# A change to a kernel

A Trainium2 kernel in raw Bass for eight cores. Each change is traced through the code before it is run; then its result is given, and at the end why.

## The inputs

From the reference program:

~~~python
kernel_name = 'mk_seq_preln_d1_jaxref_1024_c9d103'
def setup_inputs(seed: int = 0):
    np.random.seed(seed)
    _w = jnp.asarray
    def _L0_attn_setup():
        import jax, jax.numpy as jnp
        import numpy as np
        D_MODEL, D_KV, N_HEADS = (1024, 64, 16)
        NUM_BUCKETS, MAX_DIST = (32, 128)
        B, S = (2, 2048)
        def _relative_position_bucket(relative_position, num_buckets=NUM_BUCKETS, max_distance=MAX_DIST):
            nb = num_buckets // 2
            n = -relative_position
            ret = (n < 0).astype(jnp.int32) * nb
            n = jnp.abs(n)
            max_exact = nb // 2
            is_small = n < max_exact
            val_if_large = max_exact + (jnp.log(n.astype(jnp.float32) / max_exact) / np.log(max_distance / max_exact) * (nb - max_exact)).astype(jnp.int32)
            val_if_large = jnp.minimum(val_if_large, nb - 1)
            return ret + jnp.where(is_small, n, val_if_large)
        def compute_bias(rel_emb, qlen, klen):
            ctx = jnp.arange(qlen)[:, None]
            mem = jnp.arange(klen)[None, :]
            rp_bucket = _relative_position_bucket(mem - ctx)
            values = rel_emb[rp_bucket]
            return jnp.transpose(values, (2, 0, 1))[None]
        key = jax.random.key(seed)
        ks = jax.random.split(key, 6)
        sc = 1.0 / np.sqrt(D_MODEL)
        return {'inputs': jax.random.normal(ks[0], (B, S, D_MODEL), jnp.float32), 'Wq': jax.random.normal(ks[1], (D_MODEL, N_HEADS * D_KV), jnp.float32) * sc, 'Wk': jax.random.normal(ks[2], (D_MODEL, N_HEADS * D_KV), jnp.float32) * sc, 'Wv': jax.random.normal(ks[3], (D_MODEL, N_HEADS * D_KV), jnp.float32) * sc, 'Wo': jax.random.normal(ks[4], (N_HEADS * D_KV, D_MODEL), jnp.float32) * sc, 'rel_emb': jax.random.normal(ks[5], (NUM_BUCKETS, N_HEADS), jnp.float32)}
    _L0_attn_in = _L0_attn_setup()
    def _L0_ffn_setup():
        import jax, jax.numpy as jnp
        import numpy as np
        EMBED_DIM = 1024
        HIDDEN = 4 * EMBED_DIM
        BATCH, SEQ = (4, 4096)
        EPS = 1e-05
        def _quant_weight(w):
            s = jnp.clip(jnp.mean(jnp.abs(w)), EPS, None)
            wq = jnp.clip(jnp.round(w / s), -1.0, 1.0) * s
            return w + jax.lax.stop_gradient(wq - w)
        def _quant_act(x):
            scale = 127.0 / jnp.clip(jnp.max(jnp.abs(x), axis=-1, keepdims=True), EPS, None)
            xq = jnp.clip(jnp.round(x * scale), -128.0, 127.0) / scale
            return x + jax.lax.stop_gradient(xq - x)
        def _bitlinear(x, w):
            return jnp.einsum('bsi,oi->bso', _quant_act(x), _quant_weight(w))
        key = jax.random.key(seed)
        k1, k2, k3 = jax.random.split(key, 3)
        x = jax.random.normal(k1, (BATCH, SEQ, EMBED_DIM), dtype=jnp.float32)
        w1 = jax.random.normal(k2, (HIDDEN, EMBED_DIM), dtype=jnp.float32) * (1.0 / np.sqrt(EMBED_DIM))
        w2 = jax.random.normal(k3, (EMBED_DIM, HIDDEN), dtype=jnp.float32) * (1.0 / np.sqrt(HIDDEN))
        return {'x': x, 'w1': w1, 'w2': w2}
    _L0_ffn_in = _L0_ffn_setup()
    _d = {
        "L0_attn_inputs": _L0_attn_in["inputs"],
        "L0_attn_Wq": _L0_attn_in["Wq"],
        "L0_attn_Wk": _L0_attn_in["Wk"],
        "L0_attn_Wv": _L0_attn_in["Wv"],
        "L0_attn_Wo": _L0_attn_in["Wo"],
        "L0_attn_rel_emb": _L0_attn_in["rel_emb"],
        "L0_ffn_w1": _L0_ffn_in["w1"],
        "L0_ffn_w2": _L0_ffn_in["w2"],
    }
    _x0 = _d["L0_attn_inputs"]
    _d["L0_attn_inputs"] = jax.random.normal(jax.random.fold_in(jax.random.key(seed), 1), (16, 2048, 1024), dtype=_x0.dtype)
    del _x0
    return _d
~~~

## The kernel

This version passes the check below. Parts that the changes do not touch are left out, as marked.

~~~python
import contextlib
import numpy as np
import concourse.bass as bass
import concourse.mybir as mybir
from concourse.bass_utils import run_bass_kernel_spmd
F32 = mybir.dt.float32
BF16 = mybir.dt.bfloat16
FP8 = mybir.dt.float8e4
I32 = mybir.dt.int32
AF = mybir.ActivationFunctionType
ALU = mybir.AluOpType
AX = mybir.AxisListType
B_TOTAL, S_LEN, D = 16, 2048, 1024
N_HEADS, D_KV = 16, 64
HID = 4096
N_CORES = 8
B_CORE = B_TOTAL // N_CORES
TOK = B_CORE * S_LEN
NT = S_LEN // 128
EPS = 1e-5
SHIFT = 40.0
NUM_BUCKETS, MAX_DIST = 32, 128
HP = N_HEADS // 2
FAR = 90
WIN = 308
GN = 448
VW = 65
UNITS = HP * 4 * NT
LAG = 3
NEW = 7
MAGIC = 12582912.0
RSQRT_SEED = float(0x5F3759DF)
# ... lines 33 to 45 left out
def host_constants():
    bt = _bucket_table()
    gsel = np.zeros((NUM_BUCKETS, GN), dtype=np.float32)
    i = np.arange(GN)
    gsel[bt[217 - i + 2048], i] = 1.0
    jmat = np.zeros((128, 128), dtype=np.float32)
    jmat[np.arange(128), 127 - np.arange(128)] = 1.0
    return {"gsel_c": gsel, "jmat_c": jmat}
def unit_of(i):
    return i // 64, (i // 16) % 4, i % 16
def near_window(qg, kt):
    lo = 128 * kt - FAR - 512 * qg
    a, e = max(lo, 0), min(lo + WIN, 512)
    return (a, e, a - lo) if a < e else None
def left_columns(qg, kt):
    return min(max(128 * kt - 512 * qg, 0), 512)
NEAR_COUNT = [0]
# ... lines 63 to 65 left out
N_NEAR = NEAR_COUNT[-1]
def is_near(i):
    return NEAR_COUNT[i + 1] > NEAR_COUNT[i]
def pv_step(u):
    return u + LAG + {0: 2, 1: 1, 2: 1}.get(u % 16, 0)
N_STEPS = UNITS + LAG
PV_AT = [[] for _ in range(N_STEPS)]
for _u in range(UNITS):
    PV_AT[pv_step(_u)].append(_u)
N_CH = 64
W_STEPS = [i for i in range(10, UNITS) if not is_near(i)][:3 * N_CH + 7]
W_SUM = {s: c for c, s in enumerate(W_STEPS[:N_CH])}
W_TOTAL = W_STEPS[N_CH]
W_THR = W_STEPS[N_CH + 6]
W_NEG = {s: c for c, s in enumerate(W_STEPS[N_CH + 7::2])}
W_OUT = {s: c for c, s in enumerate(W_STEPS[N_CH + 8::2])}
EVICT_AT = {16 * q + 17: q for q in range(32)}
RECIP_AT = {16 * q + 22: q for q in range(32)}
BCAST_AT = {16 * q + 24: q for q in range(32)}
NORM_AT = {16 * q + 30: q for q in range(32)}
def build_nc():
    nc = bass.Bass("TRN2", target_bir_lowering=False)
    x_in = nc.dram_tensor("x_in", [TOK, D], F32, kind="ExternalInput").ap()
    wqk_in = nc.dram_tensor("wqk_in", [HP, 128, 2048], F32, kind="ExternalInput").ap()
    wv_in = nc.dram_tensor("wv_in", [128, 8, D], F32, kind="ExternalInput").ap()
    wo_in = nc.dram_tensor("wo_in", [128, 8, D], F32, kind="ExternalInput").ap()
    rel_in = nc.dram_tensor("rel_in", [NUM_BUCKETS, N_HEADS], F32, kind="ExternalInput").ap()
    w1t_in = nc.dram_tensor("w1t_in", [D, HID], F32, kind="ExternalInput").ap()
    w2t_in = nc.dram_tensor("w2t_in", [HID, D], F32, kind="ExternalInput").ap()
    gsel_c = nc.dram_tensor("gsel_c", [NUM_BUCKETS, GN], F32, kind="ExternalInput").ap()
    jmat_c = nc.dram_tensor("jmat_c", [128, 128], F32, kind="ExternalInput").ap()
    y_out = nc.dram_tensor("y_out", [TOK, D], F32, kind="ExternalOutput").ap()
    def dram(name, shape, dt):
        return nc.dram_tensor(name, shape, dt, kind="Internal").ap()
    g_dram = dram("g_dram", [N_HEADS, GN], F32)
    tab_dram = dram("tab_dram", [128, N_HEADS * WIN], BF16)
    w1q_dram = dram("w1q_dram", [D, HID], FP8)
    ln1_dram = dram("ln1_dram", [TOK, D], BF16)
    rec_dram = dram("rec_dram", [2, 1024], F32)
    wtot_dram = dram("wtot_dram", [256], F32)
    x1_dram = dram("x1_dram", [TOK, D], F32)
    xq_dram = dram("xq_dram", [TOK, D], BF16)
    hq_dram = dram("hq_dram", [TOK, HID], BF16)
    es = contextlib.ExitStack()
    with es:
        def sem(name):
            return es.enter_context(nc.semaphore(name))
        def sb(name, shape, dt, stack=es):
            return stack.enter_context(nc.sbuf_tensor(name, shape, dt))[:]
        farcol = sb("farcol", [128, 32], F32)
        farneg = sb("farneg", [128, 32], F32)
        farexp = sb("farexp", [128, 32], F32)
        zeroc = sb("zeroc", [128, 1], F32)
        magicc = sb("magicc", [128, 1], F32)
        lnst = sb("lnst", [128, 12], F32)
        lnmv = sb("lnmv", [128, 2], F32)
        nr_h = sb("nr_h", [128, 1], F32)
        nr_y = sb("nr_y", [128, 1], F32)
# ... lines 124 to 136 left out
        wscale = sb("wscale", [128, 2], F32)
        wthr = sb("wthr", [128, 4], F32)
        wdiv = sb("wdiv", [128, 2], F32)
        den = [sb(f"den{i}", [128, 8], F32) for i in range(2)]
        rec = [sb(f"rec{i}", [128, 8], F32) for i in range(2)]
        with contextlib.ExitStack() as lay:
            w2q = sb("w2q", [128, 32, 1024], FP8, lay)
            ln1T = sb("ln1T", [128, 8, S_LEN], BF16, lay)
            vt = sb("vt", [128, NT, N_HEADS * VW], BF16, lay)
            oT = sb("oT", [128, HP, S_LEN], BF16, lay)
            qT = [sb(f"qT{i}", [128, S_LEN], BF16, lay) for i in range(2)]
            kT = [sb(f"kT{i}", [128, S_LEN], BF16, lay) for i in range(2)]
            wqk = [sb(f"wqk{i}", [128, 2, 8, 128], BF16, lay) for i in range(2)]
# ... lines 150 to 154 left out
            wneg = sb("wneg", [128, 1024], BF16, lay)
# ... lines 156 to 158 left out
            tp = sb("tp", [128, N_HEADS, WIN], F32, lay)
            gst = sb("gst", [N_HEADS, GN], F32, lay)
            gsel = sb("gsel", [NUM_BUCKETS, GN], F32, lay)
            jm = sb("jm", [128, 128], F32, lay)
            rel = sb("rel", [NUM_BUCKETS, N_HEADS], F32, lay)
        with contextlib.ExitStack() as lay:
            sb("pad_w2q", [128, 32, 1024], FP8, lay)
            wo = sb("wo", [128, 8, D], BF16, lay)
            sb("pad_wo", [128, 8, D], BF16, lay)
            w1q = sb("w1q", [128, 8, HID], FP8, lay)
            sb("pad_w1q", [128, 512], FP8, lay)
            xqT = sb("xqT", [128, 8, S_LEN], BF16, lay)
            h = [sb(f"h{i}", [128, HID], BF16, lay) for i in range(2)]
# ... lines 172 to 174 left out
            lnb = [sb(f"lnb{i}", [128, D], BF16, lay) for i in range(2)]
            xr = [sb(f"xr{i}", [128, 512], F32, lay) for i in range(2)]
            z = sb("z", [128, D], F32, lay)
            xq = [sb(f"xq{i}", [128, D], BF16, lay) for i in range(2)]
            xo = [sb(f"xo{i}", [128, D], F32, lay) for i in range(3)]
        with contextlib.ExitStack() as lay:
            sb("pad_w2q2", [128, 32, 1024], FP8, lay)
            sb("pad_ln1T", [128, 8, S_LEN], BF16, lay)
            sb("pad_vt", [128, NT, N_HEADS * VW], BF16, lay)
            wv = sb("wv", [128, 8, D], BF16, lay)
        xl_first = [xl[0], xl[1], hm[0], hm[1], xo[0], xo[1]]
        lnb_first = [hqT[1].rearrange("p j c -> p (j c)")[:, 1024 * i:1024 * (i + 1)]
                     for i in range(4)]
        PS = es.enter_context(nc.psum_tensor("PS", [128, 4096], F32))
        bank = [PS[:, 512 * i:512 * (i + 1)] for i in range(8)]
# ... lines 190 to 195 left out
        tp_mm = sem("tp_mm")
# ... lines 197 to 202 left out
        xl_loaded = [sem(f"xl_loaded{i}") for i in range(2)]
        ln_made = sem("ln_made")
        ln_stored = [sem(f"ln_stored{i}") for i in range(2)]
        ln1T_loaded = [sem(f"ln1T_loaded{i}") for i in range(4)]
        wv_loaded = sem("wv_loaded")
        wo_loaded = sem("wo_loaded")
        wqk_loaded = [sem(f"wqk_loaded{i}") for i in range(2)]
        w1q_loaded = sem("w1q_loaded")
        v_mm = sem("v_mm")
        v_copied = sem("v_copied")
        pj_mm = sem("pj_mm")
        pj_copied = sem("pj_copied")
        sc_mm = sem("sc_mm")
        sc_exp = sem("sc_exp")
        sc_near = sem("sc_near")
        pv_mm = sem("pv_mm")
# ... lines 219 to 225 left out
        wch_used = sem("wch_used")
# ... lines 227 to 229 left out
        w1o_made = sem("w1o_made")
        w1o_stored = [sem(f"w1o_stored{i}") for i in range(2)]
# ... lines 232 to 246 left out
        f2_mm = sem("f2_mm")
# ... lines 248 to 250 left out
        def rows(b, t, n=128):
            return slice(b * S_LEN + 128 * t, b * S_LEN + 128 * t + n)
        def w_chunk(c):
            if c < 32:
                return w1t_in[128 * (c // 4):128 * (c // 4 + 1),
                              1024 * (c % 4):1024 * (c % 4 + 1)]
            return w2t_in[128 * (c - 32):128 * (c - 31), :]
        def w1q_chunk(c):
            return w1q_dram[128 * (c // 4):128 * (c // 4 + 1), 1024 * (c % 4):1024 * (c % 4 + 1)]
        def rec_row(s, p):
            return bass.AP(tensor=rec_dram.tensor, offset=1024 * s, ap=[[0, p], [1, 1024]])
        with nc.Block() as block:
            @block.sync
            def _(SP):
# ... lines 265 to 281 left out
                for b in range(B_CORE):
                    if b == 0:
                        for c in range(2):
                            SP.dma_start(out=wch[c], in_=w_chunk(c)).then_inc(wch_loaded[c], 16)
                    for i in range(N_STEPS):
                        if b == 0 and (i in W_SUM or i in W_OUT):
                            n = W_SUM[i] if i in W_SUM else N_CH + W_OUT[i]
                            SP.wait_ge(wch_used, n + 1)
                            if n + 2 < 2 * N_CH:
                                SP.dma_start(out=wch[n % 2], in_=w_chunk((n + 2) % N_CH)
                                             ).then_inc(wch_loaded[n % 2], 16)
                            if N_CH <= n < N_CH + 32:
                                c = n - N_CH
                                SP.wait_ge(w1o_made, c + 1)
                                SP.dma_start(out=w1q_chunk(c), in_=w1o[c % 2]
                                             ).then_inc(w1o_stored[c % 2], 16)
                        if b == 0 and i == W_TOTAL:
                            SP.wait_ge(w_summed, 1)
                            SP.dma_start(out=wtot_dram.rearrange("(p w) -> p w", w=2), in_=wtot
                                         ).then_inc(wtot_stored, 16)
                            SP.wait_ge(wtot_stored, 16)
                            SP.dma_start(out=wspread, in_=bass.AP(
# ... lines 304 to 322 left out
                            if q >= 2:
                                SP.wait_ge(o_made, q - 1)
                            SP.dma_start(out=recB[q % 2], in_=rec_row(q % 2, 64)
                                         ).then_inc(rec_spread[q % 2], 16)
                    q = 32 * b + 31
                    if b == 0:
                        SP.wait_ge(w1o_stored[0], 16 * 16)
                        SP.wait_ge(w1o_stored[1], 16 * 16)
                    SP.wait_ge(pv_mm, UNITS * (b + 1))
                    for dc in range(8):
                        SP.dma_start(out=w1q[:, dc, :], in_=w1q_dram[128 * dc:128 * (dc + 1), :]
                                     ).then_inc(w1q_loaded, 16)
                    SP.wait_ge(den_recip, q + 1)
                    SP.wait_ge(rec_spread[q % 2], 16 * (q // 2))
                    SP.dma_start(out=rec_dram[q % 2, :].rearrange("(p c) -> p c", c=8),
                                 in_=rec[q % 2]).then_inc(rec_stored[q % 2], 16)
                    SP.wait_ge(rec_stored[q % 2], 16 * (q // 2 + 1))
                    SP.wait_ge(o_made, q - 1)
                    SP.dma_start(out=recB[q % 2], in_=rec_row(q % 2, 64)
                                 ).then_inc(rec_spread[q % 2], 16)
                    def turn_xq(t):
                        n = NT * b + t
                        SP.wait_ge(xq_made, n + 1)
                        SP.dma_start(out=xq_dram[rows(b, t), :], in_=xq[n % 2]
                                     ).then_inc(xq_stored[n % 2], 16)
                        SP.wait_ge(xq_stored[n % 2], 16 * (n // 2 + 1))
                        SP.dma_start_transpose(xqT[:, :, 128 * t:128 * (t + 1)],
                                               xq_dram[rows(b, t), :]
                                               ).then_inc(xqT_loaded[n % 2], 16)
                    turn_xq(0)
                    turn_xq(1)
                    for t in range(NT):
# ... lines 355 to 359 left out
                        if t >= 2:
                            SP.wait_ge(f2_mm, 2 * (n - 1))
                        SP.dma_start_transpose(hqT[n % 2], hq_dram[rows(b, t), :]
                                               ).then_inc(hqT_loaded[n % 2], 16)
# ... lines 364 to 375 left out
            def _(G):
# ... lines 377 to 382 left out
                for b in range(B_CORE):
# ... lines 384 to 386 left out
                            "p (w d c) -> p w d c", w=2, d=8)).then_inc(wqk_loaded[hp % 2], 16)
                    G.wait_ge(pj_mm, 64 * (b + 1))
                    for j in range(8):
                        G.dma_start(out=wo[:, j, :], in_=wo_in[:, j, :]).then_inc(wo_loaded, 16)
                    if b == 0:
                        G.wait_ge(wch_used, 2 * N_CH)
                        G.wait_ge(w1o_stored[0], 16 * 16)
                        G.wait_ge(w1o_stored[1], 16 * 16)
                    for t in range(3):
                        n = NT * b + t
                        G.dma_start(out=xo[n % 3], in_=x_in[rows(b, t), :]
                                    ).then_inc(xo_loaded[n % 3], 16)
                    def store_x1(t):
                        n = NT * b + t
                        G.wait_ge(x1_made, 2 * (n + 1))
                        G.dma_start(out=x1_dram[rows(b, t), :], in_=xo[n % 3]
                                    ).then_inc(x1_stored[n % 3], 16)
                    def load_xo(t):
                        n = NT * b + t
                        G.wait_ge(z_made, n - 2)
                        G.wait_ge(x1_stored[n % 3], 16 * ((n - 3) // 3 + 1))
                        G.dma_start(out=xo[n % 3], in_=x_in[rows(b, t), :]
                                    ).then_inc(xo_loaded[n % 3], 16)
                    def load_xr(t):
                        n = NT * b + t
                        G.wait_ge(x1_stored[n % 3], 16 * (n // 3 + 1))
                        for e in range(2):
                            if n >= 1:
                                G.wait_ge(y_stored[e], 16 * n)
                            G.dma_start(out=xr[e],
                                        in_=x1_dram[rows(b, t), 512 * e:512 * (e + 1)]
                                        ).then_inc(xr_loaded[e], 16)
                    def store_y(t, e):
                        n = NT * b + t
                        G.wait_ge(y_made, 2 * n + e + 1)
                        G.dma_start(out=y_out[rows(b, t), 512 * e:512 * (e + 1)], in_=xr[e]
                                    ).then_inc(y_stored[e], 16)
# ... lines 424 to 471 left out
            def _(T):
# ... lines 473 to 481 left out
                def project(b, hp, g, m):
                    w, tg = (1, g) if g < 4 else (0, g - 4)
                    p = 64 * b + 8 * hp + g
                    if m == 0:
                        if g == 0:
                            T.wait_ge(wqk_loaded[hp % 2], 16 * (4 * b + hp // 2 + 1))
                        if hp == 0 and g < 2:
                            T.wait_ge(v_copied, 32 * (b + 1))
                        else:
                            T.wait_ge(pj_copied, p - 1)
# ... lines 492 to 494 left out
                    if m == 7:
                        mm.then_inc(pj_mm, 1)
                for b in range(B_CORE):
                    T.wait_ge(wv_loaded, 16 * 8 * (b + 1))
                    for tt in range(NT):
                        if tt % 4 == 0:
                            T.wait_ge(ln1T_loaded[tt // 4], 16 * (b + 1))
                        for e in range(2):
                            n = 32 * b + 2 * tt + e
                            if 2 * tt + e >= 2:
                                T.wait_ge(v_copied, n - 1)
                            elif b >= 1:
                                T.wait_ge(x1_made, 2 * NT * b)
                            for dc in range(8):
                                mm = T.matmul(bank[6 + e], ln1T[:, dc, 128 * tt:128 * (tt + 1)],
                                              wv[:, dc, 512 * e:512 * (e + 1)],
                                              start=(dc == 0), stop=(dc == 7))
                            mm.then_inc(v_mm, 1)
                    for g in range(8):
                        for m in range(8):
                            project(b, 0, g, m)
                    for i in range(N_STEPS):
                        if i < UNITS:
                            hp, qg, kt = unit_of(i)
                            U = UNITS * b + i
                            if kt == 0:
                                T.wait_ge(pj_copied, 64 * b + 8 * hp + 5 + qg)
                            if i < 2:
                                if b == 0:
                                    T.wait_ge(tab_made, N_HEADS)
                                else:
                                    T.wait_ge(f1_gelu, 8 * NT * b)
                            else:
                                T.wait_ge(sc_exp, U - 1)
                            for a in range(2):
                                T.matmul(bank[2 * (i % 2) + a],
                                         kT[hp % 2][64 * a:64 * (a + 1), 128 * kt:128 * (kt + 1)],
                                         qT[hp % 2][64 * a:64 * (a + 1), 512 * qg:512 * (qg + 1)],
                                         start=True, stop=True, tile_position=(64 * a, 0)
                                         ).then_inc(sc_mm, 1)
                            if hp + 1 < HP:
                                project(b, hp + 1, (i % 64) // 8, i % 8)
                        for u in PV_AT[i]:
# ... lines 538 to 540 left out
                            else:
                                T.wait_ge(sc_exp, UNITS * b + u + 1)
                            q = 32 * b + u // 16
                            for a in range(2):
                                if kt == 0:
                                    if u == 0 and b >= 1:
                                        T.wait_ge(y_made, 2 * NT * b)
                                    elif q >= 1:
                                        T.wait_ge(pv_copied, 2 * (q - 1) + a + 1)
                                mm = T.matmul(bank[4 + a][0:VW, :],
                                              vt[:, kt, VW * (2 * hp + a):VW * (2 * hp + a + 1)],
                                              ew[u % NEW][:, a, :],
                                              start=(kt == 0), stop=(kt == NT - 1))
                            mm.then_inc(pv_mm, 1)
                    def out_proj(t):
                        n = NT * b + t
                        T.wait_ge(o_made, 32 * b + 28 + t // 4 + 1)
                        for e in range(2):
                            if t == 0:
                                T.wait_ge(pj_copied, 64 * (b + 1))
                            else:
                                T.wait_ge(x1_made, 2 * (n - 1) + e + 1)
                            for j in range(8):
                                mm = T.matmul(bank[6 + e], oT[:, j, 128 * t:128 * (t + 1)],
                                              wo[:, j, 512 * e:512 * (e + 1)],
                                              start=(j == 0), stop=(j == 7))
                            mm.then_inc(wo_mm, 1)
                    def ffn_2(t):
                        n = NT * b + t
                        T.wait_ge(hqT_loaded[n % 2], 16 * (n // 2 + 1))
                        for e in range(2):
                            if t == 0:
                                T.wait_ge(pv_copied, 64 * (b + 1))
                            else:
                                T.wait_ge(y_made, 2 * (n - 1) + e + 1)
                            for j in range(32):
                                mm = T.matmul(bank[4 + e], hqT[n % 2][:, j, :],
                                              w2q[:, j, 512 * e:512 * (e + 1)],
                                              start=(j == 0), stop=(j == 31))
                            mm.then_inc(f2_mm, 1)
                    T.wait_ge(wo_loaded, 16 * 8 * (b + 1))
                    out_proj(0)
                    out_proj(1)
                    T.wait_ge(w1q_loaded, 16 * 8 * (b + 1))
                    for t in range(NT):
                        n = NT * b + t
                        T.wait_ge(xqT_loaded[n % 2], 16 * (n // 2 + 1))
                        for hg in range(8):
                            if t == 0 and hg < 4:
                                T.wait_ge(sc_exp, UNITS * (b + 1))
                            else:
                                T.wait_ge(f1_gelu, 8 * n + hg - 3)
                            for dc in range(8):
                                mm = T.matmul(bank[hg % 4], xqT[:, dc, 128 * t:128 * (t + 1)],
                                              w1q[:, dc, 512 * hg:512 * (hg + 1)],
                                              start=(dc == 0), stop=(dc == 7))
                            mm.then_inc(f1_mm, 1)
                        if t + 2 < NT:
                            out_proj(t + 2)
# ... lines 600 to 604 left out
            def _(S):
# ... lines 606 to 612 left out
                S.wait_ge(g_mm, 1)
                S.copy(gst, PS[0:N_HEADS, 0:GN]).then_inc(g_copied, 1)
                S.wait_ge(g_copied, 1)
                S.dma_start(out=g_dram, in_=gst).then_inc(g_stored, 16)
                S.wait_ge(g_stored, 16)
                S.dma_start(out=tp, in_=bass.AP(tensor=g_dram.tensor, offset=0,
                                                ap=[[1, 128], [GN, N_HEADS], [1, WIN]])
                            ).then_inc(tp_loaded, 16)
                S.wait_ge(consts_set, 1)
                for hd in range(N_HEADS):
                    S.wait_ge(tp_mm, hd + 1)
                    S.activation(out=tab[:, hd, 0:FAR], in_=bank[hd % 4][:, 0:FAR], func=AF.Exp,
                                 bias=farneg[:, 16 + hd:17 + hd], scale=1.0)
                    S.activation(out=tab[:, hd, FAR:WIN], in_=bank[hd % 4][:, FAR:WIN],
                                 func=AF.Exp, bias=farneg[:, hd:hd + 1], scale=1.0
                                 ).then_inc(tab_made, 1)
                S.wait_ge(tab_made, N_HEADS)
                S.dma_start(out=tab_dram.rearrange("p (h c) -> p h c", c=WIN), in_=tab
                            ).then_inc(tab_stored, 16)
                for b in range(B_CORE):
                    for i in range(UNITS):
                        hp, qg, kt = unit_of(i)
                        U = UNITS * b + i
                        left = left_columns(qg, kt)
                        if i >= NEW:
                            S.wait_ge(pv_mm, U - NEW + 1)
                        for a in range(2):
                            S.wait_ge(sc_mm, 2 * U + a + 1)
                            hd = 2 * hp + a
                            if left > 0:
                                ex = S.activation(out=ew[i % NEW][:, a, 0:left],
                                                  in_=bank[2 * (i % 2) + a][:, 0:left],
                                                  func=AF.Exp, bias=farexp[:, 16 + hd:17 + hd],
                                                  scale=1.0)
                            if left < 512:
                                ex = S.activation(out=ew[i % NEW][:, a, left:512],
                                                  in_=bank[2 * (i % 2) + a][:, left:512],
                                                  func=AF.Exp, bias=farexp[:, hd:hd + 1],
                                                  scale=1.0)
                        ex.then_inc(sc_exp, 1)
                    for t in range(NT):
                        n = NT * b + t
                        for hg in range(8):
                            S.wait_ge(f1_mm, 8 * n + hg + 1)
                            if hg == 0 and n >= 2:
                                S.wait_ge(hq_stored[n % 2], 16 * (n // 2))
                            S.activation(out=h[n % 2][:, 512 * hg:512 * (hg + 1)],
                                         in_=bank[hg % 4], func=AF.Gelu, bias=zeroc,
                                         scale=sxc[:, n:n + 1]).then_inc(f1_gelu, 1)
                        S.wait_ge(f1_scale, n + 1)
                        for c in range(4):
# ... lines 664 to 666 left out
                            S.activation(out=hm[c % 2], in_=h[n % 2][:, 1024 * c:1024 * (c + 1)],
                                         func=AF.Identity, bias=magicc,
                                         scale=hs127[:, n % 2:n % 2 + 1]).then_inc(f1_scaled, 1)
            @block.vector
            def _(V):
# ... lines 672 to 688 left out
                def row_stats(x):
                    for e in range(2):
                        V.bn_stats(lnst[:, 6 * e:6 * (e + 1)], x[:, 512 * e:512 * (e + 1)])
                    V.drain()
                    V.bn_aggr(lnmv, lnst)
                    V.drain()
                    rsqrt(lnmv[:, 1:2])
                def int_scale(am, s127, div, dst):
                    V.tensor_scalar(out=mclip, in0=am, scalar1=EPS, scalar2=None, op0=ALU.max)
                    V.drain()
                    V.reciprocal(mrec, mclip)
                    V.tensor_tensor(out=dst, in0=mclip, in1=div, op=ALU.mult)
                    V.drain()
                    return V.tensor_scalar(out=s127, in0=mrec, scalar1=127.0, scalar2=None,
                                           op0=ALU.mult)
                V.memset(zeroc, 0.0)
                V.memset(magicc, MAGIC)
                V.wait_ge(consts_loaded, 16 * 5)
                V.tensor_scalar(out=farneg, in0=farcol, scalar1=-1.0, scalar2=None, op0=ALU.mult)
                V.tensor_scalar(out=farexp, in0=farcol, scalar1=-SHIFT, scalar2=None, op0=ALU.add)
                V.drain().then_inc(consts_set, 1)
                for t in range(NT):
                    V.wait_ge(xlf_loaded[t % 6], 16 * (t // 6 + 1))
                    row_stats(xl_first[t % 6])
                    if t >= 4:
                        V.wait_ge(lnf_stored[t % 4], 16 * (t // 4))
                    V.tensor_scalar(out=lnb_first[t % 4], in0=xl_first[t % 6],
                                    scalar1=lnmv[:, 0:1], scalar2=nr_y, op0=ALU.subtract,
                                    op1=ALU.mult).then_inc(lnf_made, 1)
                for b in range(B_CORE):
                    ones = vt.rearrange("p t (h c) -> p t h c", c=VW)[:, :, :, 64:65]
                    if b >= 1:
                        V.wait_ge(f1_mm, 8 * NT * b)
                    V.memset(ones, 1.0)
                    for n in range(32):
                        V.wait_ge(v_mm, 32 * b + n + 1)
                        tt, e = n // 2, n % 2
                        V.tensor_copy(
                            vt[:, tt, 8 * VW * e:8 * VW * (e + 1)].rearrange(
                                "p (h c) -> p h c", c=VW)[:, :, 0:64],
                            bank[6 + e].rearrange("p (h c) -> p h c", c=64)
                        ).then_inc(v_copied, 1)
                    def copy_projection(hp, g):
                        V.wait_ge(pj_mm, 64 * b + 8 * hp + g + 1)
                        dst = kT[hp % 2] if g < 4 else qT[hp % 2]
                        V.tensor_copy(dst[:, 512 * (g % 4):512 * (g % 4 + 1)], bank[6 + g % 2]
                                      ).then_inc(pj_copied, 1)
                    def take_values(q):
                        V.wait_ge(pv_mm, 16 * (q + 1))
                        if q >= 2:
                            V.wait_ge(den_moved[q % 2], 16 * (q // 2))
                        for a in range(2):
                            V.tensor_copy(oTu[q % 2][:, 512 * a:512 * (a + 1)],
                                          bank[4 + a][0:VW, :]).then_inc(pv_copied, 1)
                    def invert(q):
                        V.wait_ge(den_moved[q % 2], 16 * (q // 2 + 1))
                        if q >= 2:
                            V.wait_ge(rec_stored[q % 2], 16 * (q // 2))
                        V.reciprocal(rec[q % 2], den[q % 2]).then_inc(den_recip, 1)
                    def normalize(q):
                        hp, qg = (q // 4) % HP, q % 4
                        V.wait_ge(rec_spread[q % 2], 16 * (q // 2 + 1))
                        for a in range(2):
                            mul = V.tensor_tensor(
                                out=oT[64 * a:64 * (a + 1), hp, 512 * qg:512 * (qg + 1)],
                                in0=oTu[q % 2][0:64, 512 * a:512 * (a + 1)],
                                in1=recB[q % 2][:, 512 * a:512 * (a + 1)], op=ALU.mult)
                        mul.then_inc(o_made, 1)
                    def sum_chunk(c):
                        V.wait_ge(wch_loaded[c % 2], 16 * (c // 2 + 1))
                        V.reduce_sum(wsum[:, c:c + 1], wch[c % 2], axis=AX.X,
                                     apply_absolute_value=True).then_inc(wch_used, 1)
                    def totals():
                        V.drain()
                        V.reduce_sum(wtot[:, 0:1], wsum[:, 0:32], axis=AX.X)
                        V.reduce_sum(wtot[:, 1:2], wsum[:, 32:64], axis=AX.X
                                     ).then_inc(w_summed, 1)
# ... lines 766 to 779 left out
                    def below(c):
                        w = c // 32
                        V.wait_ge(wch_loaded[c % 2], 16 * ((N_CH + c) // 2 + 1))
                        V.drain()
                        V.tensor_scalar(out=wneg, in0=wch[c % 2], scalar1=wthr[:, 2 + w:3 + w],
                                        scalar2=None, op0=ALU.is_lt)
                    def rounded(c):
                        w = c // 32
                        if 2 <= c < 32:
                            V.wait_ge(w1o_stored[c % 2], 16 * (c // 2))
                        V.drain()
                        made = V.scalar_tensor_tensor(
                            out=w1o[c % 2] if w == 0 else w2q[:, c - 32, :], in0=wch[c % 2],
                            scalar=wthr[:, w:w + 1], in1=wneg, op0=ALU.is_gt, op1=ALU.subtract,
                            saturate=False)
                        made.then_inc(wch_used, 1)
                        if w == 0:
                            V.drain().then_inc(w1o_made, 1)
                    for g in range(8):
                        copy_projection(0, g)
                    if b >= 1:
                        V.wait_ge(tab_loaded, 16 * b)
                    for i in range(N_STEPS):
                        if i < UNITS:
                            hp, qg, kt = unit_of(i)
                            near = near_window(qg, kt)
                            if near:
                                a, e, c = near
                                V.wait_ge(sc_exp, UNITS * b + i + 1)
                                V.tensor_tensor(out=ew[i % NEW][:, :, a:e],
                                                in0=ew[i % NEW][:, :, a:e],
                                                in1=tab[:, 2 * hp:2 * hp + 2, c:c + e - a],
                                                op=ALU.mult).then_inc(sc_near, 1)
                        if i in EVICT_AT:
                            take_values(32 * b + EVICT_AT[i])
# ... lines 815 to 831 left out
                    def residual(t):
                        n = NT * b + t
                        V.wait_ge(xo_loaded[n % 3], 16 * (n // 3 + 1))
                        for e in range(2):
                            V.wait_ge(wo_mm, 2 * n + e + 1)
                            V.tensor_tensor(out=xo[n % 3][:, 512 * e:512 * (e + 1)],
                                            in0=bank[6 + e],
                                            in1=xo[n % 3][:, 512 * e:512 * (e + 1)], op=ALU.add
                                            ).then_inc(x1_made, 1)
                    def quantize_x1(t):
# ... lines 842 to 844 left out
                        V.tensor_scalar(out=z, in0=xo[n % 3], scalar1=lnmv[:, 0:1], scalar2=nr_y,
                                        op0=ALU.subtract, op1=ALU.mult).then_inc(z_made, 1)
                        V.drain()
                        V.reduce_max(amax[:, 0:1], z, axis=AX.X, apply_absolute_value=True)
# ... lines 849 to 856 left out
                        V.tensor_scalar(out=xq[n % 2], in0=z, scalar1=-MAGIC, scalar2=None,
                                        op0=ALU.add).then_inc(xq_made, 1)
                    def finish(t, e):
                        n = NT * b + t
                        V.wait_ge(xr_loaded[e], 16 * (n + 1))
                        V.wait_ge(f2_mm, 2 * n + e + 1)
                        V.scalar_tensor_tensor(out=xr[e], in0=bank[4 + e], scalar=shc[:, n:n + 1],
                                               in1=xr[e], op0=ALU.mult, op1=ALU.add
                                               ).then_inc(y_made, 1)
# ... lines 866 to 911 left out
_NC_CACHE = None
def kernel(L0_attn_inputs, L0_attn_Wq, L0_attn_Wk, L0_attn_Wv, L0_attn_Wo,
# ... lines 914 to 916 left out
    if _NC_CACHE is None:
        _NC_CACHE = build_nc()
    nc = _NC_CACHE
    def f32(a):
        return np.asarray(a, dtype=np.float32)
    def by_rows(w):
        return np.ascontiguousarray(f32(w).reshape(8, 128, D).transpose(1, 0, 2))
    def by_pairs(w):
        return f32(w).reshape(8, 128, HP, 128).transpose(2, 1, 0, 3).reshape(HP, 128, 1024)
# ... lines 926 to 945 left out
~~~

## The check

Each version is built for the chip and then run in the instruction-level simulator with its race detector on. The run must end, and the outputs must be finite and agree with the reference within bounds. A version can fail by a data race, a semaphore race, a deadlock, NaN or inf, wrong values, a read of memory that it has not written, or a refusal by the build. The simulator fills memory that was never written with NaN and refuses most reads of bytes that still belong to an earlier tile.

## Change 1, to the kernel above

~~~diff
--- before.py
+++ after.py
@@ -100,6 +100,7 @@
     g_dram = dram("g_dram", [N_HEADS, GN], F32)
     tab_dram = dram("tab_dram", [128, N_HEADS * WIN], BF16)
     w1q_dram = dram("w1q_dram", [D, HID], FP8)
+    w2q_dram = dram("w2q_dram", [HID, D], FP8)
     ln1_dram = dram("ln1_dram", [TOK, D], BF16)
     rec_dram = dram("rec_dram", [2, 1024], F32)
     wtot_dram = dram("wtot_dram", [256], F32)
@@ -114,7 +115,9 @@
             return stack.enter_context(nc.sbuf_tensor(name, shape, dt))[:]
         farcol = sb("farcol", [128, 32], F32)
         farneg = sb("farneg", [128, 32], F32)
-        farexp = sb("farexp", [128, 32], F32)
+        farratio = sb("farratio", [128, N_HEADS], BF16)
+        shiftc = sb("shiftc", [128, 1], F32)
+        fardiff = sb("fardiff", [128, N_HEADS], F32)
         zeroc = sb("zeroc", [128, 1], F32)
         magicc = sb("magicc", [128, 1], F32)
         lnst = sb("lnst", [128, 12], F32)
@@ -140,7 +143,7 @@
         den = [sb(f"den{i}", [128, 8], F32) for i in range(2)]
         rec = [sb(f"rec{i}", [128, 8], F32) for i in range(2)]
         with contextlib.ExitStack() as lay:
-            w2q = sb("w2q", [128, 32, 1024], FP8, lay)
+            vd = sb("vd", [128, NT, N_HEADS * VW], BF16, lay)
             ln1T = sb("ln1T", [128, 8, S_LEN], BF16, lay)
             vt = sb("vt", [128, NT, N_HEADS * VW], BF16, lay)
             oT = sb("oT", [128, HP, S_LEN], BF16, lay)
@@ -162,7 +165,8 @@
             jm = sb("jm", [128, 128], F32, lay)
             rel = sb("rel", [NUM_BUCKETS, N_HEADS], F32, lay)
         with contextlib.ExitStack() as lay:
-            sb("pad_w2q", [128, 32, 1024], FP8, lay)
+            w2q = sb("w2q", [128, 32, 1024], FP8, lay)
+            sb("pad_w2q", [128, 512], FP8, lay)
             wo = sb("wo", [128, 8, D], BF16, lay)
             sb("pad_wo", [128, 8, D], BF16, lay)
             w1q = sb("w1q", [128, 8, HID], FP8, lay)
@@ -178,7 +182,7 @@
             xq = [sb(f"xq{i}", [128, D], BF16, lay) for i in range(2)]
             xo = [sb(f"xo{i}", [128, D], F32, lay) for i in range(3)]
         with contextlib.ExitStack() as lay:
-            sb("pad_w2q2", [128, 32, 1024], FP8, lay)
+            sb("pad_w2q2", [128, NT, N_HEADS * VW], BF16, lay)
             sb("pad_ln1T", [128, 8, S_LEN], BF16, lay)
             sb("pad_vt", [128, NT, N_HEADS * VW], BF16, lay)
             wv = sb("wv", [128, 8, D], BF16, lay)
@@ -206,6 +210,8 @@
         ln1T_loaded = [sem(f"ln1T_loaded{i}") for i in range(4)]
         wv_loaded = sem("wv_loaded")
         wo_loaded = sem("wo_loaded")
+        w2q_loaded = sem("w2q_loaded")
+        ratio_made = sem("ratio_made")
         wqk_loaded = [sem(f"wqk_loaded{i}") for i in range(2)]
         w1q_loaded = sem("w1q_loaded")
         v_mm = sem("v_mm")
@@ -290,11 +296,15 @@
                             if n + 2 < 2 * N_CH:
                                 SP.dma_start(out=wch[n % 2], in_=w_chunk((n + 2) % N_CH)
                                              ).then_inc(wch_loaded[n % 2], 16)
-                            if N_CH <= n < N_CH + 32:
+                            if n >= N_CH:
                                 c = n - N_CH
                                 SP.wait_ge(w1o_made, c + 1)
-                                SP.dma_start(out=w1q_chunk(c), in_=w1o[c % 2]
-                                             ).then_inc(w1o_stored[c % 2], 16)
+                                if c < 32:
+                                    SP.dma_start(out=w1q_chunk(c), in_=w1o[c % 2]
+                                                 ).then_inc(w1o_stored[c % 2], 16)
+                                else:
+                                    SP.dma_start(out=w2q_dram[128 * (c - 32):128 * (c - 31), :],
+                                                 in_=w1o[c % 2]).then_inc(w1o_stored[c % 2], 16)
                         if b == 0 and i == W_TOTAL:
                             SP.wait_ge(w_summed, 1)
                             SP.dma_start(out=wtot_dram.rearrange("(p w) -> p w", w=2), in_=wtot
@@ -326,12 +336,17 @@
                                          ).then_inc(rec_spread[q % 2], 16)
                     q = 32 * b + 31
                     if b == 0:
-                        SP.wait_ge(w1o_stored[0], 16 * 16)
-                        SP.wait_ge(w1o_stored[1], 16 * 16)
+                        SP.wait_ge(w1o_stored[0], 32 * 16)
+                        SP.wait_ge(w1o_stored[1], 32 * 16)
                     SP.wait_ge(pv_mm, UNITS * (b + 1))
                     for dc in range(8):
                         SP.dma_start(out=w1q[:, dc, :], in_=w1q_dram[128 * dc:128 * (dc + 1), :]
                                      ).then_inc(w1q_loaded, 16)
+                    SP.wait_ge(pv_mm, UNITS * (b + 1))
+                    for j in range(4):
+                        SP.dma_start(out=w2q[:, 8 * j:8 * (j + 1), :],
+                                     in_=w2q_dram[1024 * j:1024 * (j + 1), :].rearrange(
+                                         "(j p) c -> p j c", p=128)).then_inc(w2q_loaded, 16)
                     SP.wait_ge(den_recip, q + 1)
                     SP.wait_ge(rec_spread[q % 2], 16 * (q // 2))
                     SP.dma_start(out=rec_dram[q % 2, :].rearrange("(p c) -> p c", c=8),
@@ -390,8 +405,8 @@
                         G.dma_start(out=wo[:, j, :], in_=wo_in[:, j, :]).then_inc(wo_loaded, 16)
                     if b == 0:
                         G.wait_ge(wch_used, 2 * N_CH)
-                        G.wait_ge(w1o_stored[0], 16 * 16)
-                        G.wait_ge(w1o_stored[1], 16 * 16)
+                        G.wait_ge(w1o_stored[0], 32 * 16)
+                        G.wait_ge(w1o_stored[1], 32 * 16)
                     for t in range(3):
                         n = NT * b + t
                         G.dma_start(out=xo[n % 3], in_=x_in[rows(b, t), :]
@@ -547,10 +562,18 @@
                                         T.wait_ge(y_made, 2 * NT * b)
                                     elif q >= 1:
                                         T.wait_ge(pv_copied, 2 * (q - 1) + a + 1)
-                                mm = T.matmul(bank[4 + a][0:VW, :],
-                                              vt[:, kt, VW * (2 * hp + a):VW * (2 * hp + a + 1)],
-                                              ew[u % NEW][:, a, :],
-                                              start=(kt == 0), stop=(kt == NT - 1))
+                                hd = 2 * hp + a
+                                left = left_columns(qg, kt)
+                                if left > 0:
+                                    mm = T.matmul(bank[4 + a][0:VW, 0:left],
+                                                  vd[:, kt, VW * hd:VW * (hd + 1)],
+                                                  ew[u % NEW][:, a, 0:left],
+                                                  start=(kt == 0), stop=(kt == NT - 1))
+                                if left < 512:
+                                    mm = T.matmul(bank[4 + a][0:VW, left:512],
+                                                  vt[:, kt, VW * hd:VW * (hd + 1)],
+                                                  ew[u % NEW][:, a, left:512],
+                                                  start=(kt == 0), stop=(kt == NT - 1))
                             mm.then_inc(pv_mm, 1)
                     def out_proj(t):
                         n = NT * b + t
@@ -568,6 +591,8 @@
                     def ffn_2(t):
                         n = NT * b + t
                         T.wait_ge(hqT_loaded[n % 2], 16 * (n // 2 + 1))
+                        if t == 0:
+                            T.wait_ge(w2q_loaded, 16 * 4 * (b + 1))
                         for e in range(2):
                             if t == 0:
                                 T.wait_ge(pv_copied, 64 * (b + 1))
@@ -619,6 +644,8 @@
                                                 ap=[[1, 128], [GN, N_HEADS], [1, WIN]])
                             ).then_inc(tp_loaded, 16)
                 S.wait_ge(consts_set, 1)
+                S.activation(out=farratio, in_=fardiff, func=AF.Exp, bias=zeroc, scale=1.0
+                             ).then_inc(ratio_made, 1)
                 for hd in range(N_HEADS):
                     S.wait_ge(tp_mm, hd + 1)
                     S.activation(out=tab[:, hd, 0:FAR], in_=bank[hd % 4][:, 0:FAR], func=AF.Exp,
@@ -631,25 +658,13 @@
                             ).then_inc(tab_stored, 16)
                 for b in range(B_CORE):
                     for i in range(UNITS):
-                        hp, qg, kt = unit_of(i)
                         U = UNITS * b + i
-                        left = left_columns(qg, kt)
                         if i >= NEW:
                             S.wait_ge(pv_mm, U - NEW + 1)
-                        for a in range(2):
-                            S.wait_ge(sc_mm, 2 * U + a + 1)
-                            hd = 2 * hp + a
-                            if left > 0:
-                                ex = S.activation(out=ew[i % NEW][:, a, 0:left],
-                                                  in_=bank[2 * (i % 2) + a][:, 0:left],
-                                                  func=AF.Exp, bias=farexp[:, 16 + hd:17 + hd],
-                                                  scale=1.0)
-                            if left < 512:
-                                ex = S.activation(out=ew[i % NEW][:, a, left:512],
-                                                  in_=bank[2 * (i % 2) + a][:, left:512],
-                                                  func=AF.Exp, bias=farexp[:, hd:hd + 1],
-                                                  scale=1.0)
-                        ex.then_inc(sc_exp, 1)
+                        S.wait_ge(sc_mm, 2 * U + 2)
+                        S.activation(out=ew[i % NEW].rearrange("p a c -> p (a c)"),
+                                     in_=PS[:, 1024 * (i % 2):1024 * (i % 2 + 1)], func=AF.Exp,
+                                     bias=shiftc, scale=1.0).then_inc(sc_exp, 1)
                     for t in range(NT):
                         n = NT * b + t
                         for hg in range(8):
@@ -705,7 +720,9 @@
                 V.memset(magicc, MAGIC)
                 V.wait_ge(consts_loaded, 16 * 5)
                 V.tensor_scalar(out=farneg, in0=farcol, scalar1=-1.0, scalar2=None, op0=ALU.mult)
-                V.tensor_scalar(out=farexp, in0=farcol, scalar1=-SHIFT, scalar2=None, op0=ALU.add)
+                V.tensor_tensor(out=fardiff, in0=farcol[:, 16:32], in1=farcol[:, 0:16],
+                                op=ALU.subtract)
+                V.memset(shiftc, -SHIFT)
                 V.drain().then_inc(consts_set, 1)
                 for t in range(NT):
                     V.wait_ge(xlf_loaded[t % 6], 16 * (t // 6 + 1))
@@ -720,14 +737,23 @@
                     if b >= 1:
                         V.wait_ge(f1_mm, 8 * NT * b)
                     V.memset(ones, 1.0)
+                    if b == 0:
+                        V.wait_ge(ratio_made, 1)
+                    else:
+                        V.wait_ge(f2_mm, 2 * NT * b)
+                    V.tensor_copy(vd.rearrange("p t (h c) -> p t h c", c=VW)[:, :, :, 64],
+                                  farratio.unsqueeze(1).to_broadcast([128, NT, N_HEADS]))
                     for n in range(32):
                         V.wait_ge(v_mm, 32 * b + n + 1)
                         tt, e = n // 2, n % 2
-                        V.tensor_copy(
-                            vt[:, tt, 8 * VW * e:8 * VW * (e + 1)].rearrange(
-                                "p (h c) -> p h c", c=VW)[:, :, 0:64],
-                            bank[6 + e].rearrange("p (h c) -> p h c", c=64)
-                        ).then_inc(v_copied, 1)
+                        by_head = bank[6 + e].rearrange("p (h c) -> p h c", c=64)
+                        cols = slice(8 * VW * e, 8 * VW * (e + 1))
+                        V.tensor_copy(vt[:, tt, cols].rearrange(
+                            "p (h c) -> p h c", c=VW)[:, :, 0:64], by_head)
+                        V.tensor_tensor(
+                            out=vd[:, tt, cols].rearrange("p (h c) -> p h c", c=VW)[:, :, 0:64],
+                            in0=by_head, in1=farratio[:, 8 * e:8 * (e + 1)].unsqueeze(2
+                                ).to_broadcast([128, 8, 64]), op=ALU.mult).then_inc(v_copied, 1)
                     def copy_projection(hp, g):
                         V.wait_ge(pj_mm, 64 * b + 8 * hp + g + 1)
                         dst = kT[hp % 2] if g < 4 else qT[hp % 2]
@@ -785,16 +811,14 @@
                                         scalar2=None, op0=ALU.is_lt)
                     def rounded(c):
                         w = c // 32
-                        if 2 <= c < 32:
+                        if c >= 2:
                             V.wait_ge(w1o_stored[c % 2], 16 * (c // 2))
                         V.drain()
-                        made = V.scalar_tensor_tensor(
-                            out=w1o[c % 2] if w == 0 else w2q[:, c - 32, :], in0=wch[c % 2],
-                            scalar=wthr[:, w:w + 1], in1=wneg, op0=ALU.is_gt, op1=ALU.subtract,
-                            saturate=False)
-                        made.then_inc(wch_used, 1)
-                        if w == 0:
-                            V.drain().then_inc(w1o_made, 1)
+                        V.scalar_tensor_tensor(out=w1o[c % 2], in0=wch[c % 2],
+                                               scalar=wthr[:, w:w + 1], in1=wneg, op0=ALU.is_gt,
+                                               op1=ALU.subtract, saturate=False
+                                               ).then_inc(wch_used, 1)
+                        V.drain().then_inc(w1o_made, 1)
                     for g in range(8):
                         copy_projection(0, g)
                     if b >= 1:
~~~

### Trace

1. The diff, hunk by hunk.
 - DRAM: new `w2q_dram`.
 - Constants: `farexp` removed; `farratio` (bf16), `shiftc`, `fardiff` added.
 - First layout: `w2q` (32768 B per partition) becomes `vd`, 16*16*65*2 = 33280 B, at the layout's base.
 - Second layout: `w2q` plus a 512 B pad. Third layout: pad resized to 33280 B.
 - Semaphores `w2q_loaded`, `ratio_made`.
 - SP: all 64 rounded chunks go to DRAM, w1o waits become 32*16, four `w2q` loads. G: the same w1o waits.
 - T: PV split into `vd`/`vt` columns in banks 4 and 5; `ffn_2` waits `w2q_loaded`.
 - S: `farratio` exp; one exp over two banks per unit.
 - V: `fardiff`, `shiftc`, `vd` ratio column, `vd` values, `rounded` always into `w1o`.

2. Algebra. Previously left columns got exp(s+far[16+h]-SHIFT) and right columns exp(s+far[h]-SHIFT). Now every column gets exp(s-SHIFT), and left columns use `vd` = v*exp(far[16+h]-far[h]). The common factor exp(-far[h]) divides out, because column 64 of `vd` holds the ratio and that of `vt` holds 1. In `near_window`, column c of `tab` is c = column - (left bound - 90), so c < FAR is exactly left of `128*kt-512*qg`; `tab` divides by the same far value as before. The bf16 ratio carries well under one percent error, shared by numerator and denominator. The algebra holds.

3. PV accumulation. Can the two pieces of one bank clear each other's bits? At kt=0, `left_columns` gives max(-512*qg,0)=0, so a single `vt` matmul with start=True covers 512 columns. For qg=1: kt=5 gives left=128, both pieces with start=False; kt=8 gives 512, `vd` only; kt=15 the same. For qg=3, kt=15: left=384, both with stop=True. No second start in an open group; the Trainium skill says a matmul without the first flag adds where the bit is set, and kt=0 set every column. `mm` is always assigned, and `pv_mm` still rises once per unit. The unpacking of `qg` is in lines 538-540, left out, so its name there is not established; T's score section uses `hp, qg, kt = unit_of(i)`.

4. Merged exp. `sc_mm` reaches 2U+2 after both heads' matmuls. Unit 0 reads PS columns 0:1024 (banks 0, 1), unit 1 banks 2, 3, unit 511 banks 2, 3. The skill's errata page allows one instruction to read several PSUM banks. T reuses a pair only after `sc_exp >= U-1`, which counts the exp of unit U-2. `ew` reuse still waits `pv_mm >= U-6`. `shiftc` and `zeroc` are set before `V.drain().then_inc(consts_set, 1)`, which S awaits. Closed.

5. Weight path. c=0 and 1 need no wait; c=32 waits `w1o_stored[0] >= 256`, sixteen stores (c=0..30); c=63 waits `w1o_stored[1] >= 496`, thirty-one stores (c=1..61). SP issues those in step order after `w1o_made >= c+1`, raised by a drain after the write. `W_STEPS` has 199 entries; slices from 71 and 72 by two give 64 each. At c=63 SP waits `w1o_made >= 64`, which 64 drains supply. No cycle: the store for c needs only `rounded(c)`, and `rounded(c)` needs only store c-2, issued earlier. The totals 32*16 per slot match.

6. `w2q` load. `w2q_dram[1024*j:...]` with "(j p) c -> p j c" puts row 128*(8j+k)+p at `w2q[p, 8j+k, :]`, matching the earlier index c-32. SP has awaited all stores, and `pv_mm >= UNITS*(b+1)` ends every read of `vd`, whose bytes `w2q` takes. T awaits 64*(b+1) increments before `ffn_2(0)`. At b=1, V writes `vd` after `f2_mm >= 32`, all 32 groups of b=0. Closed in both directions.

7. Offsets. Layout one after `vd` moves by 512 B; layout two has 32768+512 before `wo`; layout three's pad is 33280. `wo`, `w1q`, `xqT`, `wv` keep their overlays on `ln1T`, `vt`, `oT`, `oT`. Growth is about 0.5 KiB and several widths are left out, so no total is formed.

8. `vd` values. in0 is one PSUM operand, in1 an SBUF broadcast, out SBUF bf16: legal by the one-PSUM-input rule. `v_copied` moved to the later of two V reads of the bank; V is strict FIFO. `project` waits `v_copied >= 32*(b+1)` before PV on T, covering both value writes and the earlier ratio column.

9. The base bytes at the start. `w2q` was idle in the first layout until its first rounding at a late step. Its successor `vd` is written before any `v_mm` wait. What else lives at the base? The setup layout holds `tp` (16*308*4 = 19712 B), `gst` 1792, `gsel` 1792, `jm` 512, `rel` 64: 23872 B, which fits inside 32768. Its opening is within lines 156-158, left out; the diff changes no pad there, though it resizes the other two layouts that name `w2q`. The printed pads `pad_w2q` and `pad_w2q2` belong to layouts two and three. With no pad, `tp` starts at the base, on `vd`. Other spots look poorer: `ln1T`, `vt` ones and `wv` over `oT` are all written early.

10. Is the early `vd` write ordered against `tp`? S: copies `gst`, waits `g_stored`, issues the DMA into `tp` with `.then_inc(tp_loaded, 16)`, waits `consts_set`, then the activation raising `ratio_made`. S does not wait `tp_loaded` in between, so `ratio_made` says nothing about the DMA having landed, nor about T's reads of `tp` counted by `tp_mm`. V: after 16 LN tiles it waits `ratio_made >= 1` and runs `V.tensor_copy(vd...[:, :, :, 64], ...)`. The `v_mm` wait, which would put T's in-order `tp` matmuls behind it, comes only in the following loop.

11. Do V's earlier waits supply an order? `consts_loaded`, `xlf_loaded` and `lnf_stored` concern constants, x and LN stores; none is `tp_loaded`, `tp_mm` or `tab_made`. `gsel`, `rel` and `gst` are ordered, since `g_mm` and `g_stored` precede `ratio_made` on S. The `tp` bytes alone are not. Column 64 is written at byte 128 + 130*k for 256 values of k, so about 150 of the bf16 writes fall in `tp`'s 19712 B. The DMA write of `tp` and T's reads have no order against V. Timing may let `tp` be consumed first, but the detector needs an order.

12. Weighing. Steps 2 and 4 to 8 close, and in step 3 the bits, apart from the unseen unpack of `qg`. A fault that stands is V's ratio-column write against the `tp` DMA and T's reads. It depends on the setup layout starting at the base, which the sizes and pad names favour but lines 156-158 do not show. It would be met early, before the first `v_mm` wait. The forecast is a data race in SBUF, with a pass remaining if the unseen lines place `tp` elsewhere.

Verdict before the run: it fails with a data race (chance of passing: 34 in 100).

### Result

The version failed with a data race.

~~~text
RaceCondition: Single-core race (core 0)
WRITE(vd) without proper synchronization with prior op READ(jm) which is PE instruction #17, but this WRITE is only synchronized with PE instructions through #1.
Prior Instruction I-1998 :  PE Matmult out=[dt.float32@PS_set+1536:[[4096, 128], [1, 308]]] in=[dt.float32@tp_set+4620:[[4928, 128], [1, 308]], dt.float32@jm_set:[[128, 128], [1, 128]]] start_tensor_calc=True stop_tensor_calc=True tile_size=(128, 128) tile_position=(0, 0)  update:S[tp_mm]++1
Current Instruction I-19953 : DVE TensorCopy out=[dt.bfloat16@vd_set+64:[[16640, 128], [65, 256]]] in=[dt.bfloat16@farratio_set:[[16, 128], [0, 16], [1, 16]]] 
~~~

## Why change 1 failed

Another version passed the same check. Against the failing version:

~~~diff
--- before.py
+++ after.py
@@ -568,7 +568,8 @@
                                     mm = T.matmul(bank[4 + a][0:VW, 0:left],
                                                   vd[:, kt, VW * hd:VW * (hd + 1)],
                                                   ew[u % NEW][:, a, 0:left],
-                                                  start=(kt == 0), stop=(kt == NT - 1))
+                                                  start=(kt == 0),
+                                                  stop=(kt == NT - 1 and left == 512))
                                 if left < 512:
                                     mm = T.matmul(bank[4 + a][0:VW, left:512],
                                                   vt[:, kt, VW * hd:VW * (hd + 1)],
@@ -739,6 +740,7 @@
                     V.memset(ones, 1.0)
                     if b == 0:
                         V.wait_ge(ratio_made, 1)
+                        V.wait_ge(tp_mm, N_HEADS)
                     else:
                         V.wait_ge(f2_mm, 2 * NT * b)
                     V.tensor_copy(vd.rearrange("p t (h c) -> p t h c", c=VW)[:, :, :, 64],
~~~

The message names the pair. The write is V's `tensor_copy` of `farratio` into column 64 of `vd`; the read is of `jm` by PE instruction #17. Its input `tp_set+4620`, 15*308, marks head 15 of `N_HEADS` = 16, and it updates `tp_mm`. `vd` thus shares bytes with `jm`, a setup buffer that T still reads.

Just before the copy V waits only for `ratio_made`. S raises it after `g_mm`, `g_stored` and `consts_set`; S has issued the DMA into `tp` but not waited for it, nor for `tp_mm`. Hence "only synchronized with PE instructions through #1", likely the `g_mm` matmul. The `v_mm` wait that would put the `tp` matmuls behind V stands in the loop after the copy. Before the change `w2q` held these bytes and was first written by late `rounded` calls, after `v_mm` waits.

`V.wait_ge(tp_mm, N_HEADS)` cures this: all sixteen matmuls have then finished. The `stop=` edit does not bear on this pair.

The deciding rule, from the Trainium skill's overview, is that engines run in parallel and only semaphores order them, so the hazard is real on a chip: an early V write would corrupt `jm`, and `tp` where it shares the bytes, and so `tab`. Sixteen LN tiles delay V, so whether it wins there is not run.

The trace in hindsight. Steps 10 and 11 decided it: `ratio_made` carries no order with T's `tp_mm` matmuls. Step 11 is false in "The `tp` bytes alone are not": `jm` is read by the same sixteen matmuls, is equally unordered, and is the buffer the message names. Step 5 is false in "`rounded(c)` needs only store c-2": `below(c)` also waits for `wch_loaded` and writes the `wneg` that `rounded(c)` reads; that load is issued by SP two chunks earlier, so no cycle follows. Step 9 rested on a left-out opening and inferred the setup layout's place; the message settles that `jm` shares bytes with `vd`. The unseen unpack of `qg` in step 3 is not settled by the failure, which comes earlier; the version that passed leaves those lines as they are, so they hold.

To carry over. When a buffer that is written early replaces one that was written late at the same bytes, list every earlier buffer overlaid there and check that the new writer waits for the last reader of each, not merely for the producer of its own input.
